# A change to a kernel

A Trainium2 kernel in raw Bass. Each change is traced through the code before it is run; then its result is given, and at the end why.

## The inputs

From the reference program:

~~~python
kernel_name = 'mk_gnn_preln_d1_gnn_r32_9c816e'
~~~

The reference program's inputs, by name, type and shape:

~~~text
x: float32 [3125, 128]
src: int32 [103125]
dst: int32 [103125]
edge_attr_16: float32 [103125, 16]
L0_gnn_W1: float32 [5, 256, 256]
L0_gnn_B1: float32 [5, 256]
L0_gnn_BNW: float32 [5, 256]
L0_gnn_BNB: float32 [5, 256]
L0_gnn_W2: float32 [5, 128, 256]
L0_gnn_B2: float32 [5, 128]
L0_gnn_EW: float32 [5, 128, 16]
L0_gnn_EB: float32 [5, 128]
~~~

## The kernel

This version passes the check below. Parts that the changes do not touch are left out, as marked.

~~~python
import concourse.bass as bass
from concourse import mybir
from contextlib import ExitStack
P = 128
N_NODES, D = 3125, 128
N_EDGES, EDGE_F = 103125, 16
HID = 2 * D
LAYERS = 5
EPS = 1e-5
NODE_TILES = -(-N_NODES // P)
LAST_ROWS = N_NODES - (NODE_TILES - 1) * P
REC = 1 + EDGE_F
GW = 3
SG = 6
SC = SG * GW
COLS = 25 * 7 * SC
STRIPS = COLS // SC
GROUPS = COLS // GW
CHUNKS = 7
CW = COLS // CHUNKS
CSTRIPS = CW // SC
WIN_G = P
WIN = 2 * P
STEP = 8
AW = NODE_TILES * GW
AP = AW + 1
SLOTS = 2
DST_SLOTS = 2
CNT_BANKS = 3
FIRSTS = -(-N_EDGES // WIN) - 1
LIN = (FIRSTS + 1) * WIN
PAIRS = LIN + WIN
FAR = 1 << 20
STRIPS0, GB = 10, 126
BLOCK0 = STRIPS0 * SG
BLOCKS = 1 + -(-(GROUPS - BLOCK0) // GB)
KEYG = BLOCK0 + (BLOCKS - 1) * GB
CHUNK_GROUPS = GROUPS // CHUNKS
OV = 2
KEYS = KEYG + OV * CHUNKS
ROW_TILES = 33
RUN = 11
TILES = ROW_TILES * NODE_TILES
STEPS = -(-(-(-N_EDGES // P)) // RUN)
DW = 40
# ... lines 46 to 51 stand in the diff
PAD_TILES = TILES + NODE_TILES
BATCHES = PAD_TILES // BATCH
UNITS = -(-NODE_TILES // 4)
UW = 4 * P
TERMS = 6
SK = TERMS * REC
PIECES = 2
UPPER = 64
LW = 504
# ... lines 61 to 65 left out
FIRST_UNITS = 4
# ... lines 67 to 71 left out
F32, BF16, FP16, I32 = mybir.dt.float32, mybir.dt.bfloat16, mybir.dt.float16, mybir.dt.int32
AX = mybir.AxisListType
W1A, W2T, B1, BNW, BNB, B2 = 0, 256, 512, 514, 516, 518
# ... lines 75 to 86 stand in the diff
SPARE_ROWS, LO_AT = 6, 2250
AGG0_AT, AGG0_SPAN = 68, 106
class Steps:
    def __init__(self, engine, sem, base=0):
        self.engine, self.sem, self.base, self.n = engine, sem, base, 0
    def then(self, ins):
        self.n += 1
        ins.then_inc(self.sem, 1)
        self.engine.wait_ge(self.sem, self.base + self.n)
def in_block(b):
    return BLOCK0 if b == 0 else GB
# ... lines 98 to 116 left out
def overflow_at(c):
    return OV_AT[c] + sum(at < OV_AT[c] for at in OV_AT)
def window_of(i, q):
# ... lines 120 to 125 stand in the diff
    return HALVES.index((c, h))
def ln_tiles(u, at):
    return range(2 * (u - at), min(2 * (u - at) + 2, NODE_TILES)) if at <= u else ()
# ... lines 129 to 135 stand in the diff
        def sem(name):
            return whole.enter_context(nc.semaphore(name))
        def sb(ctx, name, shape, dt):
            return ctx.enter_context(nc.sbuf_tensor(name, shape, dt))
        banks = [whole.enter_context(nc.psum_tensor(f"bank{i}", [P, 512], F32)) for i in range(8)]
        adj_t = sb(whole, "adj", [P, NODE_TILES * COLS], BF16)
# ... lines 142 to 145 left out
        agg0 = h1[:, 1, :]
        s6 = sb(whole, "edge_sums", [SK, COLS], BF16)
        cst = sb(whole, "const_rows", [P, C_COLS], F32)
        wp = sb(whole, "weights", [P, WP_COLS], F32)
        mp = h1[:, 0, COLS - MP_COLS:COLS]
        ident_pad = sb(whole, "ident", [P, 2 * SC + P], BF16)
        ident = ident_pad[:, SC:SC + P]
# ... lines 153 to 214 left out
        with ExitStack() as ctx:
# ... lines 216 to 228 left out
            ones = sb(ctx, "ones", [P, 1], F32)
# ... lines 230 to 246 left out
            lo_oh = [carve(PAIR * SG * P), h1[:, 1, LO_AT:LO_AT + PAIR * SG * P // 2].bitcast(BF16)]
            a_oh = [carve(PAIR * SG * AP) for _ in range(SLOTS)]
# ... lines 249 to 255 stand in the diff
            piece = agg0[0:SK, at:at + CW // 2].bitcast(BF16)
            at += CW // 2
            iota_d = agg0[:, at:at + DW]
            assert at + DW <= 4 * CW and LO_AT >= 5 * CW
            at = LO_AT + PAIR * SG * P // 2
            ov_st = agg0[:, at:at + OV * AW // 2].bitcast(BF16)
            assert at + OV * AW // 2 <= COLS
            words = adj_t[:, :].bitcast(I32).rearrange("p (k w) -> p k w", k=NODE_TILES)
# ... lines 264 to 285 left out
            def a_st(b):
                return adj[0:in_block(b), 2 * b + 1, STAGE + 5 * WIN_G:STAGE + 6 * WIN_G]
            def less_st(b):
                return wordsf[0:in_block(b), 2 * b + 1, s0:s0 + FIRSTS]
            def within_st(b):
                return wordsf[0:in_block(b), 2 * b + 1, s0 + WIN_G:s0 + WIN_G + WIN]
            first_i = words[:, 2 * BLOCKS, s0:s0 + FIRSTS]
# ... lines 293 to 298 stand in the diff
            tab = wordsf[:, :, TAB_AT // 2:TAB_AT // 2 + ROW_TILES]
            x_st = wordsf[:, :, X_AT // 2:X_AT // 2 + D]
            attr_i = wordsf[:, :, ATTR_AT // 2:ATTR_AT // 2 + ROW_TILES * REC]
# ... lines 302 to 309 left out
            s_lidx = sem("row_indices_made")
# ... lines 311 to 329 left out
            s_attr = [sem(f"attr_rows{m}_loaded") for m in range(len(ATTR_PARTS))]
            s_x = sem("x_loaded")
            s_zero = sem("x_pad_zeroed")
            s_diag_m = sem("piece_matrices_made")
            s_oh = sem("onehots_made")
# ... lines 335 to 340 stand in the diff
            s_stk = sem("stack_written")
            s_pc = sem("stack_piece_out")
# ... lines 343 to 358 left out
            cnt_ps, att_ps, stack_ps, agg0_ps = banks[0:CNT_BANKS], banks[3:5], banks[5], banks[6:8]
# ... lines 360 to 363 left out
            def equal(out, values, key, n, j):
                pairs = values[:, 0:n].rearrange("p (c t) -> p c t", t=2)
                return nc.vector.tensor_tensor(out.rearrange("p (j c t) -> p j c t", j=j, t=2),
                                               pairs.unsqueeze(1).to_broadcast([P, j, n // 2, 2]),
                                               key.unsqueeze(2).to_broadcast([P, j, n // 2, 2]), ALU.is_equal)
            def agg0_products(k, c, bank, stop):
                for s in pieces_of(k):
                    last = nc.tensor.matmul(bank[:, 0:CW], hp[:, k, s, :], adj[:, k, ds(c * CW, CW)],
# ... lines 372 to 378 stand in the diff
                                        skip_group_check=True)
            def stacked_out(out, w):
                return nc.scalar.activation(out, stack_ps[0:SK, 0:w], ACT.Identity, bias=cst[0:SK, PLUS1:PLUS1 + 1])
            with nc.Block() as block:
                @block.sync
                def _(sp):
                    sp.dma_start(first_i, first.partition_broadcast(P)).then_inc(s_first, 16)
                    at = 0
                    for h in range(2):
                        n = DST_ROWS[h] * ROW_TILES
                        sp.dma_start(dst_st(h), dst_win[:, at:at + n]).then_inc(s_dst, 16)
                        at += n
                    def attr_rows(m):
                        a, b = ATTR_PARTS[m]
                        sp.dma_start(attr_i[:, a:b, :],
                                     attr[:, a * ROW_TILES * REC:b * ROW_TILES * REC].rearrange(
# ... lines 395 to 400 stand in the diff
                    attr_rows(2)
                    sp.wait_ge(s_zero, 1)
# ... lines 403 to 408 left out
                    sp.dma_start(wp[:, :], wpack[0]).then_inc(l_wp, 16)
                    sp.dma_start(mp, mpack[0]).then_inc(l_mp, 16)
                    sp.wait_ge(s_start, BLOCKS)
# ... lines 412 to 435 left out
                def _(pool):
# ... lines 437 to 497 left out
                    for u in range(STRIPS):
                        if u == PICK_AT:
                            pool.wait_ge(s_step, 3 * SPARE_ROWS)
# ... lines 501 to 508 left out
                    pool.wait_ge(s_ov, OV * CHUNKS)
                @block.vector
                def _(dve):
# ... lines 512 to 517 stand in the diff
                        V.tensor_tensor(dst_oh[:, i % DST_SLOTS, :].rearrange("p (q w) -> p q w", q=RUN),
                                        iota_d.unsqueeze(1).to_broadcast([P, RUN, DW]),
                                        rel_d[:, k, t:t + RUN].unsqueeze(2).to_broadcast([P, RUN, DW]),
                                        ALU.is_equal).then_inc(s_doh, 1)
# ... lines 522 to 524 left out
                    def row_indices(a, b):
                        n = in_block(a)
                        V.tensor_copy(row_i[0:n, a:b], count1[0:n, a:b]).then_inc(s_lidx, 1)
# ... lines 528 to 603 left out
                    for u in range(STRIPS):
                        for c in range(CHUNKS):
                            if u == OV_AT[c]:
                                dve.wait_ge(s_kout, 2 * (BLOCKS + 1))
                                one_hots(overflow_batch(c), KEYG + c * OV, OV)
                        if u % PAIR == 0:
                            strips = min(PAIR, STRIPS - u)
                            dve.wait_ge(s_kout, 2 * (block_of(u + strips - 1) + 1))
                            one_hots(batch_at(u), SG * u, strips * SG)
                        if u + LEAD < STEPS:
                            dst_one_hots(u + LEAD)
                        if u == 0:
                            dve.wait_ge(l_c, 16)
                            dve.wait_ge(s_ident, 1)
# ... lines 618 to 623 stand in the diff
                            if u == keys_strip(b):
                                keys(b)
# ... lines 626 to 629 left out
                        if u == SHIFT_AT:
# ... lines 631 to 633 left out
                            V.tensor_tensor(ln_shift, ln_minus, ln_rstd, ALU.mult).then_inc(s_sh, 1)
# ... lines 635 to 659 left out
                    V.tensor_scalar(w1, w1, 1.0 / LN_SCALE, None, ALU.mult).then_inc(w1_scaled, 1)
# ... lines 661 to 668 left out
                def _(pe):
                    def transpose_keys(bank, at, st, n):
                        return nc.tensor.matmul(bank[:, at:at + n], st, ident[0:n, 0:n], start=(at == 0), stop=True,
# ... lines 672 to 680 stand in the diff
                        else:
                            for n, st in enumerate((ov_lo, ov_a)):
                                for i in range(OV):
                                    last = transpose_keys(bank, n * GB + i * CHUNKS, st[:, i * WIN_G:(i + 1) * WIN_G], CHUNKS)
                        last.then_inc(s_tr, 1)
                    def counts(n, batch, first, tiles, own=None):
# ... lines 687 to 691 left out
                        for g in range(tiles):
                            last = nc.tensor.matmul(cnt_ps[n % CNT_BANKS][:, g * AW:(g + 1) * AW], lo[:, g * P:(g + 1) * P],
                                                    a[:, g * AP:g * AP + AW], start=(g == 0), stop=True,
                                                    skip_group_check=True)
                        if own is not None:
                            to = cnt_ps[n % CNT_BANKS][:, 0:SG * AW].rearrange("p (g k m) -> p g k m", g=SG, m=GW)
                            for k in range(own * SC // P, min((own * SC + SC - 1) // P, NODE_TILES - 1) + 1):
                                at = SC + own * SC - k * P
                                last = nc.tensor.matmul(to[:, :, k, :], ident, ident_pad[:, at:at + SC], start=False, stop=True,
# ... lines 701 to 707 stand in the diff
                                pe.wait_ge(s_attr[m], 16)
                        for q in range(RUN):
                            t = (i % 3) * RUN + q
                            c0 = window_of(i, q)
                            for c in range(CHUNKS):
# ... lines 713 to 731 stand in the diff
                    for n in range(WARM_START):
                        nc.tensor.matmul(agg0_ps[1][:, 0:P], iota_lo[:, :], iota_lo[:, :], start=True, stop=True)
                    for i in range(LEAD):
                        attr_step(i)
                    transposes(0)
                    for u in range(STRIPS):
# ... lines 738 to 740 left out
                        for b in range(1, BLOCKS):
                            if u == keys_strip(b) + 1:
                                transposes(b)
                        if u == OV_KEYS_AT + 1:
                            transposes(BLOCKS)
# ... lines 746 to 751 stand in the diff
                                if c >= 1:
                                    pe.wait_ge(s_s6, c)
                                stack(CW).then_inc(s_stk, 1)
                            if u == step_strip(last_step(c)) + 4:
                                pe.wait_ge(s_diag_m, 1)
                                pe.wait_ge(s_pc, 2 * c + 1)
                                take_off(diag_a, CW).then_inc(s_stk, 1)
                            if u == step_strip(last_step(c)) + 6:
                                pe.wait_ge(s_pc, 2 * c + 2)
                                take_off(diag_b, CW).then_inc(s_stk, 1)
# ... lines 762 to 783 left out
                    for k in range(NODE_TILES):
# ... lines 785 to 788 left out
                        last = agg0_products(k, c, agg0_ps[c % 2], k == NODE_TILES - 1)
                    last.then_inc(s_agg0, 1)
                    for n in range(WARM_TAIL):
                        nc.tensor.matmul(att_ps[1][:, 0:CW], adj[:, 0, 0:P], adj[:, 0, 0:CW], start=True, stop=True)
                @block.scalar
                def _(act):
                    def keys_out(b):
# ... lines 796 to 810 stand in the diff
                    def high_piece(i):
                        act.wait_ge(s_y, min(4 * i + 4, NODE_TILES))
                        nc.scalar.activation(units(hp, i)[:, :, 0, :], units(x_st, i), ACT.Copy).then_inc(s_hi, 1)
                    def chunk_out(c):
# ... lines 815 to 817 left out
                        nc.scalar.activation(agg0[:, c * CW:(c + 1) * CW], agg0_ps[c % 2][:, 0:CW],
                                             ACT.Copy).then_inc(s_agg0_ev, 1)
                    keys_out(0)
                    for u in range(STRIPS):
                        for c in range(CHUNKS):
                            if u == OV_AT[c]:
                                n = overflow_at(c)
                                act.wait_ge(s_cnt, n + 1)
                                if c >= 1:
                                    act.wait_ge(s_ov, OV * c)
                                nc.scalar.activation(ov_st, cnt_ps[n % CNT_BANKS][:, 0:OV * AW],
                                                     ACT.Copy).then_inc(s_ev, 1)
# ... lines 830 to 835 stand in the diff
                        if u == OV_KEYS_AT + 1:
                            keys_out(BLOCKS)
                        for c in range(CHUNKS):
                            at = u - step_strip(last_step(c))
                            if at == 1:
# ... lines 841 to 847 stand in the diff
                                act.wait_ge(s_stk, 3 * c + 1)
                                stacked_out(piece, CW).then_inc(s_pc, 1)
                            if at == 5:
                                act.wait_ge(s_stk, 3 * c + 2)
                                stacked_out(piece, CW).then_inc(s_pc, 1)
                            if at == 7:
                                act.wait_ge(s_stk, 3 * c + 3)
                                stacked_out(s6[:, c * CW:(c + 1) * CW], CW).then_inc(s_s6, 1)
                        for k in ln_tiles(u, SUMS_AT):
                            if k == 0:
                                act.wait_ge(s_x, 32)
                            nc.scalar.activation(x_st[:, k, :], x_st[:, k, :], ACT.Copy, accum_out=ln_sum[:, k:k + 1]
                                                 ).then_inc(s_sum, 1)
                            if k == NODE_TILES - 1:
                                act.wait_ge(s_sum, NODE_TILES)
                                nc.scalar.activation(ln_minus, ln_sum, ACT.Copy, scale=-1.0 / D).then_inc(s_minus, 1)
# ... lines 864 to 869 stand in the diff
                                act.wait_ge(s_mv, NODE_TILES)
                                nc.scalar.activation(ln_sd, ln_sq, ACT.Sqrt, bias=cst[:, EPSC:EPSC + 1], scale=1.0 / D
# ... lines 872 to 919 left out
            with nc.If(general > 0):
                with nc.Block() as block:
# ... lines 922 to 991 left out
                    def _(pe):
                        def batch(u, t):
                            pe.wait_ge(s_goh, u * BATCHES + t + 1)
                            for g in range(SG):
                                for j in range(BATCH):
                                    n = g * BATCH + j
                                    nc.tensor.matmul(cnt_ps[0][:, g * AW:(g + 1) * AW], g_lo[:, j * P:(j + 1) * P],
                                                     g_a[:, n * AP:n * AP + AW], start=False, stop=True,
                                                     skip_group_check=True)
                            for j in range(BATCH):
                                last = nc.tensor.matmul(att_ps[0][0:REC, 0:SC], g_attr[:, j * REC:(j + 1) * REC],
                                                        g_dst[:, j * SC:(j + 1) * SC], start=False, stop=True,
                                                        skip_group_check=True)
                            last.then_inc(s_gcnt, 1)
                        pe.wait_ge(s_gset, 1)
                        with pe.Fori(0, STRIPS) as u:
                            nc.tensor.matmul(cnt_ps[0][:, 0:SG * AW], g_zero[:, 0:P], g_zero[:, 0:SG * AW], start=True, stop=True,
                                             skip_group_check=True)
                            nc.tensor.matmul(att_ps[0][:, 0:SC], g_zero[:, 0:P], g_zero[:, 0:SC], start=True, stop=True,
                                             skip_group_check=True)
# ... lines 1012 to 1018 stand in the diff
                            take_off(diag_b, SC).then_inc(s_gstack, 1)
# ... lines 1020 to 1023 left out
                        with pe.Fori(0, CHUNKS) as c:
                            nc.tensor.matmul(agg0_ps[0][:, 0:CW], g_zero[:, 0:P], g_zero[:, 0:CW], start=True, stop=True,
                                             skip_group_check=True)
                            def both(k, moving):
                                for s in pieces_of(0):
                                    last = nc.tensor.matmul(agg0_ps[0][:, 0:CW], hp[:, ds(k, 1), s, :].rearrange("p a f -> p (a f)"), moving,
# ... lines 1030 to 1034 left out
                            with pe.Fori(0, NODE_TILES - 1) as k:
                                both(k, adj[:, ds(k, 1), ds(c * CW, CW)].rearrange("p a c -> p (a c)"))
                                pe.wait_ge(s_gload, (c * NODE_TILES + k + 1) * 16)
                                both(k, rest_view(0, CW)).then_inc(s_gfree, 1)
                            single(adj[:, NODE_TILES - 1, ds(c * CW, CW)])
                            pe.wait_ge(s_gload, (c + 1) * (NODE_TILES * 16))
                            single(rest_view(0, CW)).then_inc(s_gfree, 1)
# ... lines 1042 to 1044 left out
                    @block.scalar
                    def _(act):
# ... lines 1047 to 1053 stand in the diff
                            stacked_out(piece[:, 0:SC], SC).then_inc(s_gpc, 1)
                            act.wait_ge(s_gstack, 3 * u + 3)
                            stacked_out(s6[:, ds(u * SC, SC)], SC).then_inc(s_gs6, 1)
                        with act.Fori(0, CHUNKS) as c:
                            act.wait_ge(s_gagg, c + 1)
                            nc.scalar.activation(agg0[:, ds(c * CW, CW)], agg0_ps[0][:, 0:CW], ACT.Copy).then_inc(s_gagg_ev, 1)
        with ExitStack() as ctx:
            tail = sb(ctx, "last_unit", [P, 2 * D], F32)
            uw = sb(ctx, "bound_parts", [P, HID], F32)
            mt = uw[0:SK, :]
            row = sb(ctx, "bound_row", [P, 4, D], F32)
            ones = sb(ctx, "ones2", [P, P], F32)
            stats = sb(ctx, "bn_stats", [P, 2, CHUNKS * 6], F32)
# ... lines 1067 to 1074 stand in the diff
            w1_ps = [banks[4:6], banks[6:8]]
            def w1_bank(c, h):
# ... lines 1077 to 1094 left out
            bn_ready = sem("bn_ready")
            relu_done = sem("relu_done")
            w2_done = sem("w2_done")
            t_done = sem("bias_added")
# ... lines 1099 to 1105 stand in the diff
                ((3, 0), (6, 0)),
                ((4, 0), (8, 0)),
# ... lines 1108 to 1131 left out
            with nc.Block() as block:
# ... lines 1133 to 1261 left out
                def _(act):
# ... lines 1263 to 1274 left out
                    def deviation(l, h):
                        act.wait_ge(mv_done, 2 * l + h + 1)
                        nc.scalar.activation(sd[:, h:h + 1], mv[:, h, 1:2], ACT.Sqrt, bias=cst[:, EPSC:EPSC + 1]).then_inc(sd_done, 1)
                    def relu(h, a, b):
                        v = h1[:, h, a:b]
                        nc.scalar.activation(v, v, ACT.Relu, bias=shift[:, h, 0:1], scale=scale[:, h:h + 1]).then_inc(relu_done, 1)
                    def relu_bank(c, h):
                        nc.scalar.activation(h1[:, h, columns(c)], w1_bank(c, h), ACT.Relu, bias=shift[:, h, 1:2],
                                             scale=scale[:, h:h + 1]).then_inc(relu_done, 1)
                    def high_piece(l, u):
                        act.wait_ge(t_done, l * UNITS + u + 1)
# ... lines 1286 to 1297 stand in the diff
                        relu_bank(4, 1)
                        if not final:
# ... lines 1300 to 1326 left out
                def _(dve):
                    V = nc.vector
                    def weights(l, final):
# ... lines 1330 to 1332 left out
                        V.tensor_scalar(w1, w1, inv[:, 0:1], None, ALU.mult).then_inc(w1_scaled, 1)
# ... lines 1334 to 1342 left out
                    def bn(l, h, steps):
                        one = slice(h, h + 1)
# ... lines 1345 to 1358 stand in the diff
                        V.tensor_scalar(v, v, 0.0, None, ALU.max).then_inc(dve_relu_done, 1)
# ... lines 1360 to 1370 stand in the diff
                        assert steps.n == BN_STEPS
                    def add_bias(l, u):
                        k, r = tiles_of(u), rows_of(u)
                        dve.wait_ge(w2_done, l * UNITS + u + 1)
                        V.tensor_tensor(unit_view(0, u), w2_view(u),
                                        wp[0:r, B2:B2 + D].unsqueeze(1).to_broadcast([r, k, D]), ALU.add).then_inc(t_done, 1)
                    def low_piece(l, u):
                        dve.wait_ge(hi_done, l * UNITS + u + 1)
                        low = hp_view(u, 1) if u < UNITS - 1 else half_of(1).unsqueeze(1)
                        V.scalar_tensor_tensor(low, unit_view(0, u), 0.0, hp_view(u, 0), ALU.max,
                                               ALU.subtract).then_inc(hp_done, 1)
# ... lines 1382 to 1413 left out
def kernel(x, src, dst, edge_attr_16, L0_gnn_W1, L0_gnn_B1, L0_gnn_BNW, L0_gnn_BNB, L0_gnn_W2, L0_gnn_B2,
# ... lines 1415 to 1427 left out
    attr = by_tile(rec, 0).reshape(P, PAD_TILES * REC)
# ... lines 1429 to 1432 left out
    dst_lin = np.ascontiguousarray(pair[:LIN, 1])
    far = np.full(ORDER * P + 1, FAR, np.int32)
    far[:N_EDGES] = np.asarray(dst)
    order = np.stack([far[p * ORDER:(p + 1) * ORDER + 1] for p in range(P)])
    tiles = np.array([window_of(t // RUN, t % RUN) + DW // 2 for t in range(TILES)], np.int32).repeat(P)
    tiles[:N_EDGES] = np.asarray(dst)
    dst_win = np.ascontiguousarray(tiles.reshape(TILES, P).T)
    first = np.ascontiguousarray(dst_lin[WIN::WIN].reshape(1, FIRSTS))
    w1, w2 = np.asarray(L0_gnn_W1), np.asarray(L0_gnn_W2)
    ew, eb = np.asarray(L0_gnn_EW), np.asarray(L0_gnn_EB)
    wpack = np.zeros((LAYERS, P, WP_COLS), np.float32)
    wpack[:, :, W1A:W1A + HID] = w1[:, :, :D].transpose(0, 2, 1)
    wpack[:, :, W2T:W2T + HID] = w2.transpose(0, 2, 1).reshape(LAYERS, 2, P, D).transpose(0, 2, 1, 3).reshape(LAYERS, P, HID)
    for at, v in ((B1, L0_gnn_B1), (BNW, L0_gnn_BNW), (BNB, L0_gnn_BNB)):
        wpack[:, :, at:at + 2] = np.asarray(v).reshape(LAYERS, 2, P).transpose(0, 2, 1)
    wpack[:, :, B2:B2 + D] = np.asarray(L0_gnn_B2)[:, None, :]
    mpack = np.zeros((LAYERS, P, MP_COLS), np.float32)
# ... lines 1450 to 1453 left out
    consts = np.zeros((P, C_COLS), np.float32)
    for t, (s_piece, m_piece) in enumerate(((0, 0), (0, 1), (0, 2), (1, 0), (1, 1), (2, 0))):
        rows = slice(t * REC, (t + 1) * REC)
        consts[t * REC, PLUS1] = 1.0
        consts[rows, S_A] = -1.0 if s_piece >= 1 else 0.0
# ... lines 1459 to 1471 stand in the diff
    out = nc.dram_tensor("out", (N_NODES, D), F32, kind="ExternalOutput").ap()
# ... lines 1473 to 1478 stand in the diff
~~~

## The check

Each version is built for the chip and then run in the instruction-level simulator with its race detector on. The run must end, and the outputs must be finite and agree with the reference within bounds. A version can fail by a data race, a semaphore race, a deadlock, NaN or inf, wrong values, a read of memory that it has not written, or a refusal by the build. The simulator fills memory that was never written with NaN and refuses most reads of bytes that still belong to an earlier tile. The race detector takes semaphore waits and drains, with what follows from them, as order. Queue order serves between TensorE's matmuls and transposes, except in the row-tile case below; on another engine it does not order a compute instruction's write after an earlier compute instruction's read, whatever the distance. It also counts as data races, when nothing orders them, two engines on one PSUM bank and 32-partition quadrant, reads included; two matmuls from different row tiles of one tiling mode into one bank and quadrant; and two Pool instructions in which different Q7 cores both read or both write the same 16 partitions, the cores being counted from each operand's start partition. A wait on an engine's compute instruction covers its earlier compute instructions. Most reads of SBUF or PSUM bytes last written under another tensor's name are refused, padding included.

## Change 1, to the kernel above

~~~diff
--- before.py
+++ after.py
@@ -46,6 +46,9 @@
 LEAD = 6
 ATTR_PARTS = ((0, 2), (2, 4), (4, 9), (9, 16), (16, 25))
 DST_ROWS = (13, 12)
+ACT_FIRST, ACT_STEPS, ACT_RUN = 18, 28, 4
+ACT_ROWS, MIDDLE = 2 * RUN + 1, DW // 2
+ACT_PARTS = RUN * ACT_STEPS // ACT_RUN
 ORDER = -(-N_EDGES // P)
 SELF_TILE = TILES
 BATCH = 5
@@ -75,12 +78,15 @@
 WP_COLS = 646
 W1B, EWB = 0, 256
 MP_COLS = 256 + SK
-PLUS1, S_A, S_B, M_A, M_B, EPSC, ZERO, STACK = 0, 1, 2, 3, 4, 5, 6, 8
+PLUS1, S_A, S_B, M_A, M_B, EPSC, ZERO, ACT_BASE, STACK = 0, 1, 2, 3, 4, 5, 6, 7, 7 + ACT_RUN
+GROUP_COLS = 32
+COL_GROUPS = P // GROUP_COLS
 C_COLS = STACK + SK
 ds = bass.ds
 STAGE, DST_AT, TAB_AT, X_AT, ATTR_AT = 616, 1640, 1706, 1772, 2028
 SUMS_AT, SQUARES_AT, SHIFT_AT, NORM_AT = 7, 20, 34, 36
 BOUNDS_TILE = 14
+KEYS_OUT_AT, KEYS_IN_AT = 3, 6
 PICK_AT, OV_KEYS_AT, CHECK_AT = 32, 45, 74
 PAIR = 2
 OV_AT = (56, 60, 74, 98, 124, 148, 170)
@@ -120,6 +126,11 @@
     return P * (i // 3) + 43 * (i % 3) + 4 * q - 17
 def last_step(c):
     return max(i for i in range(STEPS) if window_of(i, 0) < (c + 1) * CW)
+def act_index(i):
+    s, odd = divmod(i - ACT_FIRST, 2)
+    return s if not odd and 0 <= s < ACT_STEPS else None
+def vector_steps(i):
+    return sum(act_index(j) is None for j in range(i))
 def step_strip(i):
     return max(i - LEAD, 0)
 def half_at(c, h):
@@ -129,7 +140,8 @@
 def agg0_steps(u):
     n = CHUNKS * NODE_TILES - NODE_TILES
     return [(j // NODE_TILES, j % NODE_TILES) for j in range(n) if AGG0_AT + j * AGG0_SPAN // n == u]
-def gin_program(nc, x, first, dst_lin, pair_lin, order, dst_win, src, dst, attr, consts, wpack, mpack, out, rest_dram, starts, picks):
+def gin_program(nc, x, first, dst_lin, pair_lin, order, dst_win, src, dst, attr, consts, wpack, mpack, dst_act, pattern, ones_row, out,
+                rest_dram, starts, picks, keys_dram):
     assert COLS % CHUNKS == 0 and CW % SC == 0 and CHUNKS % 2 == 1 and UNITS % 2 == 1
     assert SG * AW <= 512 and PAD_TILES % BATCH == 0 and TILES * P >= N_EDGES and STEPS * RUN <= TILES
     with ExitStack() as whole:
@@ -249,7 +261,7 @@
             key_lo = carve(KEYS * 2).rearrange("p (g t) -> p g t", t=2)
             uw0, row0 = lo_oh[0][:, 0:2 * HID].bitcast(F32), lo_oh[0][:, 2 * HID:2 * HID + 8 * D].bitcast(F32).rearrange("p (n f) -> p n f", n=4)
             ab0, ub0 = a_oh[0][:, 0:8].bitcast(F32), a_oh[0][:, 8:12].bitcast(F32)
-            sums = agg0[0:REC, 0:CW]
+            sums = agg0[:, 0:CW]
             at = CW
             dst_oh = agg0[:, at:at + DST_SLOTS * RUN * DW].rearrange("p (b x) -> p b x", b=DST_SLOTS)
             at += DST_SLOTS * RUN * DW
@@ -293,6 +305,20 @@
             assert 2 * BLOCKS + 3 <= 21 and max(FIRSTS, 2 * WIN_G + WIN) <= 512 and STAGE + 1024 <= DST_AT
             def dst_st(h):
                 return words[:, 2 * BLOCKS + 1 + h, s0:s0 + DST_ROWS[h] * ROW_TILES]
+            half = adj_t[:, :].bitcast(FP16).rearrange("p (k c) -> p k c", k=NODE_TILES)
+            win_dst = words[0:ACT_PARTS, 21, s0:s0 + ACT_RUN * P]
+            win_key = half[0:ACT_PARTS, 22, STAGE:STAGE + ACT_RUN * P]
+            win_square = half[0:ACT_PARTS, 22, STAGE + ACT_RUN * P:STAGE + 2 * ACT_RUN * P]
+            windows = half[0:ACT_ROWS, 2 * BLOCKS, STAGE + 1024 - RUN * DW:STAGE + 1024]
+            LONG, SHORT, SHORT_AT = 8, 3, STAGE + 1024 - 3 * P
+            def key_row(s):
+                if s < 2 * LONG:
+                    return half[0:ACT_ROWS, 2 * BLOCKS + 1 + s // LONG, STAGE + s % LONG * P:STAGE + (s % LONG + 1) * P]
+                r, at = divmod(s - 2 * LONG, SHORT)
+                return half[0:ACT_ROWS, r, SHORT_AT + at * P:SHORT_AT + (at + 1) * P]
+            long_rows = half[:, 2 * BLOCKS + 1:2 * BLOCKS + 3, STAGE:STAGE + LONG * P]
+            short_rows = half[:, 0:(ACT_STEPS - 2 * LONG) // SHORT, SHORT_AT:SHORT_AT + SHORT * P]
+            assert ACT_PARTS <= P and (ACT_STEPS - 2 * LONG) % SHORT == 0 and (ACT_STEPS - 2 * LONG) // SHORT <= 4
             def squares(k):
                 return adj[:, 21 + k // 8, STAGE + k % 8 * D:STAGE + (k % 8 + 1) * D]
             rel_d = wordsf[:, :, DST_AT // 2:DST_AT // 2 + ROW_TILES]
@@ -335,6 +361,12 @@
             s_cnt = sem("tiles_counted")
             s_ev = sem("counts_evacuated")
             s_doh = sem("dst_onehots_made")
+            s_win = sem("act_windows_loaded")
+            s_keys = sem("act_keys_made")
+            s_kst = sem("act_keys_stored")
+            s_kld = sem("act_keys_loaded")
+            s_dist = sem("distances_made")
+            s_aoh = sem("act_onehots_made")
             s_step = sem("attr_step_summed")
             s_att = sem("attr_chunk_summed")
             s_sums = sem("attr_chunk_out")
@@ -372,7 +404,10 @@
                                             start=(k == 0 and s == 0), stop=stop and s == pieces_of(k)[-1])
                 return last
             def stack(w):
-                return nc.tensor.matmul(stack_ps[0:SK, 0:w], cst[0:REC, STACK:STACK + SK], sums[:, 0:w],
+                return nc.tensor.matmul(stack_ps[0:SK, 0:w], cst[:, STACK:STACK + SK], sums[:, 0:w],
+                                        start=True, stop=True, skip_group_check=True)
+            def stack_general(w):
+                return nc.tensor.matmul(stack_ps[0:SK, 0:w], cst[0:REC, STACK:STACK + SK], sums[0:REC, 0:w],
                                         start=True, stop=True, skip_group_check=True)
             def take_off(diag, w):
                 return nc.tensor.matmul(stack_ps[0:SK, 0:w], diag[:, :], piece[:, 0:w], start=False, stop=True,
@@ -395,6 +430,7 @@
                                          "p (k x) -> p k x", k=b - a)).then_inc(s_attr[m], 16)
                     attr_rows(0)
                     sp.dma_start(cst[:, :], consts).then_inc(l_c, 16)
+                    sp.dma_start(win_dst, dst_act).then_inc(s_win, 16)
                     sp.wait_ge(s_row[0], 16)
                     attr_rows(1)
                     sp.wait_ge(s_pair[0], 16)
@@ -512,6 +548,8 @@
                     V = nc.vector
                     steps = Steps(dve, s_chain)
                     def dst_one_hots(i):
+                        if act_index(i) is not None:
+                            return
                         if i >= DST_SLOTS:
                             dve.wait_ge(s_step, i - DST_SLOTS + 1)
                         k, t = i // 3, (i % 3) * RUN
@@ -618,6 +656,13 @@
                             V.tensor_scalar(diag_a[:, :], ident[0:SK, 0:SK], cst[0:SK, S_A:S_A + 1], None, ALU.mult)
                             V.tensor_scalar(diag_b[:, :], ident[0:SK, 0:SK], cst[0:SK, S_B:S_B + 1], None,
                                             ALU.mult).then_inc(s_diag_m, 1)
+                        if u == 1:
+                            dve.wait_ge(s_win, 16)
+                            for j in range(ACT_RUN):
+                                last = V.tensor_scalar(win_key[:, j * P:(j + 1) * P], win_dst[:, j * P:(j + 1) * P],
+                                                       cst[0:ACT_PARTS, ACT_BASE + j:ACT_BASE + j + 1], None, ALU.subtract)
+                            steps.then(last)
+                            V.tensor_tensor(win_square, win_key, win_key, ALU.mult).then_inc(s_keys, 1)
                         for b in range(1, BLOCKS):
                             if u == starts_strip(b):
                                 block_starts(b)
@@ -672,9 +717,9 @@
                                                 skip_group_check=True)
                     def transposes(b):
                         pe.wait_ge(s_key, 2 * b + 2)
-                        if b >= 2:
-                            pe.wait_ge(s_kout, 2 * b - 2)
-                        bank = agg0_ps[b % 2]
+                        if b >= 1:
+                            pe.wait_ge(s_kout, 2 * b)
+                        bank = agg0_ps[0]
                         if b < BLOCKS:
                             transpose_keys(bank, 0, lo_st(b), in_block(b))
                             last = transpose_keys(bank, GB, a_st(b), in_block(b))
@@ -701,7 +746,10 @@
                                                         skip_group_check=True)
                         last.then_inc(s_cnt, 1)
                     def attr_step(i):
-                        pe.wait_ge(s_doh, i + 1)
+                        if act_index(i) is None:
+                            pe.wait_ge(s_doh, vector_steps(i) + 1)
+                        else:
+                            pe.wait_ge(s_aoh, act_index(i) + 1)
                         k = i // 3
                         for m, (a, _) in enumerate(ATTR_PARTS):
                             if i == 3 * a:
@@ -713,19 +761,30 @@
                                 a, b = max(c0, c * CW), min(c0 + DW, (c + 1) * CW)
                                 if a >= b:
                                     continue
-                                opens = c not in begun
-                                if opens:
+                                g = (i * RUN + q) % COL_GROUPS
+                                if c not in begun:
                                     begun.add(c)
                                     if c >= 2:
                                         pe.wait_ge(s_sums, c - 1)
-                                last = nc.tensor.matmul(att_ps[c % 2][0:REC, a - c * CW:b - c * CW],
+                                    nc.tensor.matmul(att_ps[c % 2][:, 0:CW], ident, ident_pad[:, 0:1].to_broadcast([P, CW]),
+                                                     start=True, stop=True, skip_group_check=True)
+                                last = nc.tensor.matmul(att_ps[c % 2][g * GROUP_COLS:g * GROUP_COLS + REC, a - c * CW:b - c * CW],
                                                         attr_i[:, k, t * REC:(t + 1) * REC],
                                                         dst_oh[:, i % DST_SLOTS, q * DW + a - c0:q * DW + b - c0],
-                                                        start=opens, stop=True, skip_group_check=True)
+                                                        start=False, stop=True, skip_group_check=True)
                         last.then_inc(s_step, 1)
                         for c in range(CHUNKS):
                             if i == last_step(c):
                                 pe.sem_inc(s_att, 1)
+                    def distances(s):
+                        if s == 0:
+                            pe.wait_ge(s_kld, 64)
+                        if s == 2 * LONG:
+                            pe.wait_ge(s_kld, 112)
+                        if s >= 1:
+                            pe.wait_ge(s_aoh, s)
+                        nc.tensor.matmul(agg0_ps[1][:, 0:RUN * DW], key_row(s), windows, start=True, stop=True,
+                                         skip_group_check=True).then_inc(s_dist, 1)
                     begun = set()
                     pe.wait_ge(s_ident, 1)
                     pe.wait_ge(s_iota, 1)
@@ -746,6 +805,8 @@
                         counts(strip_at(u), batch_at(u), u % PAIR * SG, SG, u)
                         if u + LEAD < STEPS:
                             attr_step(u + LEAD)
+                        if act_index(u + LEAD + 1) is not None:
+                            distances(act_index(u + LEAD + 1))
                         for c in range(CHUNKS):
                             if u == step_strip(last_step(c)) + 2:
                                 pe.wait_ge(s_sums, c + 1)
@@ -796,15 +857,25 @@
                         act.wait_ge(s_tr, b + 1)
                         for n, out in enumerate((key_lo, key_a)):
                             if b < BLOCKS:
-                                src_ps = agg0_ps[b % 2][:, n * GB:n * GB + in_block(b)]
+                                src_ps = agg0_ps[0][:, n * GB:n * GB + in_block(b)]
                                 nc.scalar.activation(out[:, base_of(b):base_of(b) + in_block(b)],
                                                      src_ps.unsqueeze(2).to_broadcast([P, in_block(b), 2]),
                                                      ACT.Copy).then_inc(s_kout, 1)
                             else:
-                                src_ps = agg0_ps[b % 2][:, n * GB:n * GB + OV * CHUNKS].rearrange("p (i c) -> p c i", i=OV)
+                                src_ps = agg0_ps[0][:, n * GB:n * GB + OV * CHUNKS].rearrange("p (i c) -> p c i", i=OV)
                                 nc.scalar.activation(out[:, KEYG:KEYG + OV * CHUNKS].rearrange("p (c i) t -> p c i t", i=OV),
                                                      src_ps.unsqueeze(3).to_broadcast([P, CHUNKS, OV, 2]),
                                                      ACT.Copy).then_inc(s_kout, 1)
+                    def act_one_hots(i):
+                        act.wait_ge(s_dist, act_index(i) + 1)
+                        act.wait_ge(s_step, i - DST_SLOTS + 1)
+                        nc.scalar.activation(dst_oh[:, i % DST_SLOTS, :], agg0_ps[1][:, 0:RUN * DW], ACT.Relu).then_inc(s_aoh, 1)
+                    def load_keys(rows, a, b, k):
+                        for m in range(2):
+                            act.dma_start(rows[m * RUN:(m + 1) * RUN], keys_dram[m][:, a * P:b * P].rearrange("q (k x) -> q k x", k=k)
+                                          ).then_inc(s_kld, 16)
+                        act.dma_start(rows[2 * RUN:ACT_ROWS], ones_row[:, a * P:b * P].rearrange("q (k x) -> q k x", k=k)
+                                      ).then_inc(s_kld, 16)
                     def normalise(k):
                         nc.scalar.activation(x_st[:, k, :], x_st[:, k, :], ACT.Relu, bias=ln_shift[:, k:k + 1],
                                              scale=ln_rstd[:, k:k + 1]).then_inc(s_y, 1)
@@ -830,6 +901,19 @@
                         n = strip_at(u)
                         act.wait_ge(s_cnt, n + 1)
                         nc.scalar.activation(out_view(u), bank_view(n % CNT_BANKS), ACT.Copy).then_inc(s_ev, 1)
+                        if act_index(u + LEAD + 1) is not None:
+                            act_one_hots(u + LEAD + 1)
+                        if u == KEYS_OUT_AT:
+                            act.wait_ge(s_keys, 1)
+                            act.wait_ge(s_lidx, 3)
+                            for m, part in enumerate((win_key, win_square)):
+                                act.dma_start(keys_dram[m].rearrange("q (a x) -> (q a) x", x=ACT_RUN * P), part).then_inc(s_kst, 16)
+                            act.dma_start(windows, pattern).then_inc(s_kld, 16)
+                        if u == KEYS_IN_AT:
+                            act.wait_ge(s_kst, 32)
+                            load_keys(long_rows, 0, 2 * LONG, 2)
+                            act.wait_ge(s_key, 4)
+                            load_keys(short_rows, 2 * LONG, ACT_STEPS, (ACT_STEPS - 2 * LONG) // SHORT)
                         for b in range(1, BLOCKS):
                             if u == keys_strip(b) + 1:
                                 keys_out(b)
@@ -841,7 +925,7 @@
                                 act.wait_ge(s_att, c + 1)
                                 if c >= 1:
                                     act.wait_ge(s_stk, 3 * c - 2)
-                                nc.scalar.activation(sums, att_ps[c % 2][0:REC, 0:CW], ACT.Copy).then_inc(s_sums, 1)
+                                nc.scalar.activation(sums, att_ps[c % 2][:, 0:CW], ACT.Copy).then_inc(s_sums, 1)
                             if at == 3:
                                 if c == 0:
                                     act.wait_ge(l_c, 16)
@@ -864,6 +948,7 @@
                         for k in ln_tiles(u, SQUARES_AT):
                             if k == 0:
                                 act.wait_ge(s_minus, 1)
+                                act.wait_ge(s_kst, 32)
                             nc.scalar.activation(squares(k), x_st[:, k, :], ACT.Square, bias=ln_minus[:, k:k + 1],
                                                  accum_out=ln_sq[:, k:k + 1]).then_inc(s_mv, 1)
                             if k == NODE_TILES - 1:
@@ -1012,7 +1097,7 @@
                             with pe.Fori(0, BATCHES) as t:
                                 batch(u, t)
                             pe.wait_ge(s_gev, u + 1)
-                            stack(SC).then_inc(s_gstack, 1)
+                            stack_general(SC).then_inc(s_gstack, 1)
                             pe.wait_ge(s_gpc, 2 * u + 1)
                             take_off(diag_a, SC).then_inc(s_gstack, 1)
                             pe.wait_ge(s_gpc, 2 * u + 2)
@@ -1047,7 +1132,7 @@
                         with act.Fori(0, STRIPS) as u:
                             act.wait_ge(s_gcnt, (u + 1) * BATCHES)
                             nc.scalar.activation(out_view(u), bank_view(0), ACT.Copy)
-                            nc.scalar.activation(sums[:, 0:SC], att_ps[0][0:REC, 0:SC], ACT.Copy).then_inc(s_gev, 1)
+                            nc.scalar.activation(sums[0:REC, 0:SC], att_ps[0][0:REC, 0:SC], ACT.Copy).then_inc(s_gev, 1)
                             act.wait_ge(s_gstack, 3 * u + 1)
                             stacked_out(piece[:, 0:SC], SC).then_inc(s_gpc, 1)
                             act.wait_ge(s_gstack, 3 * u + 2)
@@ -1067,8 +1152,8 @@
             small = sb(ctx, "bn_small", [P, 28], F32)
             mv = small[:, 0:4].rearrange("p (h s) -> p h s", h=2)
             ab = small[:, 4:8]
-            sd, rstd, scale, ub = (small[:, a:a + 2] for a in range(8, 16, 2))
-            means, ms, shift = (small[:, a:a + 4].rearrange("p (h s) -> p h s", h=2) for a in range(16, 28, 4))
+            sd, rstd, scale, ub, minus_w = (small[:, a:a + 2] for a in range(8, 18, 2))
+            minus, shift = (small[:, a:a + 4].rearrange("p (h s) -> p h s", h=2) for a in range(20, 28, 4))
             x_res = hp_t[:, 0:2 * NODE_TILES * D].bitcast(F32).rearrange("p (k f) -> p k f", k=NODE_TILES)
             agg_ps, edge_ps, bound_ps = (banks[3], banks[0]), banks[1], banks[2]
             w2_ps = banks[0:FIRST_UNITS]
@@ -1099,7 +1184,7 @@
             hi_done = sem("high_piece_done")
             o_done = sem("out_added")
             o_st = sem("out_stored")
-            BN_STEPS = 8
+            BN_STEPS = 7
             RELU_WAITS = (
                 ((1, 0), (5, 0)),
                 ((2, 0), (0, 1)),
@@ -1286,12 +1371,12 @@
                         nc.scalar.activation(hp_view(u, 0), unit_view(0, u), ACT.Relu).then_inc(hi_done, 1)
                     def normalise(l, final):
                         deviation(l, 0)
-                        act.wait_ge(bn_ready, 2 * l + 1)
+                        act.wait_ge(bn_ready, 4 * l + 2)
                         for u in range(3):
                             relu(0, u * UW, (u + 1) * UW)
                         deviation(l, 1)
                         relu(0, 3 * UW, 4 * UW)
-                        act.wait_ge(bn_ready, 2 * l + 2)
+                        act.wait_ge(bn_ready, 4 * l + 4)
                         relu(1, 0, UW)
                         relu(1, 2 * UW, 3 * UW)
                         relu(1, 3 * UW, LATE * LW)
@@ -1345,14 +1430,15 @@
                         dve.wait_ge(st_done, l * len(HALVES) + half_at(CHUNKS - 1, h) + 1)
                         V.bn_aggr(mv[:, h, :], stats[:, h, :]).then_inc(mv_done, 1)
                         dve.wait_ge(mv_done, 2 * l + h + 1)
-                        V.tensor_tensor(means[:, h, 0:1], mv[:, h, 0:1], wp[:, B1 + h:B1 + h + 1], ALU.add)
-                        V.tensor_copy(means[:, h, 1:2], mv[:, h, 0:1])
+                        V.scalar_tensor_tensor(minus[:, h, 0:1], mv[:, h, 0:1], wp[:, B1 + h:B1 + h + 1], minus_w[:, one], ALU.add,
+                                               ALU.mult)
+                        steps.then(V.tensor_tensor(minus[:, h, 1:2], mv[:, h, 0:1], minus_w[:, one], ALU.mult))
                         dve.wait_ge(sd_done, 2 * l + h + 1)
                         steps.then(V.reciprocal(rstd[:, one], sd[:, one]))
-                        steps.then(V.tensor_tensor(scale[:, one], rstd[:, one], wp[:, BNW + h:BNW + h + 1], ALU.mult))
-                        steps.then(V.tensor_tensor(ms[:, h, :], means[:, h, :], scale[:, one].to_broadcast([P, 2]), ALU.mult))
-                        V.tensor_tensor(shift[:, h, :], wp[:, BNB + h:BNB + h + 1].to_broadcast([P, 2]), ms[:, h, :],
-                                        ALU.subtract).then_inc(bn_ready, 1)
+                        V.tensor_tensor(scale[:, one], rstd[:, one], wp[:, BNW + h:BNW + h + 1], ALU.mult).then_inc(bn_ready, 1)
+                        V.scalar_tensor_tensor(shift[:, h, :], minus[:, h, :], rstd[:, one],
+                                               wp[:, BNB + h:BNB + h + 1].to_broadcast([P, 2]), ALU.mult,
+                                               ALU.add).then_inc(bn_ready, 1)
                     def relu(l, h, a, b, steps):
                         v = h1[:, h, a:b]
                         steps.then(V.tensor_scalar(v, v, scale[:, h:h + 1], shift[:, h, 0:1], ALU.mult, ALU.add))
@@ -1360,11 +1446,12 @@
                     def normalise(l):
                         steps = Steps(dve, bn_c, l * BN_STEPS)
                         dve.wait_ge(l_c, 16)
+                        steps.then(V.tensor_scalar(minus_w, wp[:, BNW:BNW + 2], -1.0, None, ALU.mult))
                         for h in range(2):
                             for c in range(LATE, CHUNKS):
                                 statistics(l, c, h)
                             bn(l, h, steps)
-                        dve.wait_ge(bn_ready, 2 * l + 2)
+                        dve.wait_ge(bn_ready, 4 * l + 4)
                         dve.wait_ge(h1_ev, (l + 1) * EVICTED)
                         relu(l, 1, UW, 2 * UW, steps)
                         relu(l, 0, 4 * UW, (LATE + 1) * LW, steps)
@@ -1459,13 +1546,27 @@
         consts[rows, S_B] = -1.0 if s_piece >= 2 else 0.0
         consts[rows, M_A] = -1.0 if m_piece >= 1 else 0.0
         consts[rows, M_B] = -1.0 if m_piece >= 2 else 0.0
-        consts[0:REC, STACK + t * REC:STACK + (t + 1) * REC] = np.eye(REC)
+        for g in range(COL_GROUPS):
+            consts[g * GROUP_COLS:g * GROUP_COLS + REC, STACK + t * REC:STACK + (t + 1) * REC] = np.eye(REC)
     consts[:, EPSC] = EPS
+    act_steps = [ACT_FIRST + 2 * n for n in range(ACT_STEPS)]
+    own_dst = tiles.reshape(TILES, P)
+    dst_act = np.stack([np.concatenate([own_dst[i * RUN + q] for i in act_steps[a * ACT_RUN:(a + 1) * ACT_RUN]])
+                        for q in range(RUN) for a in range(ACT_STEPS // ACT_RUN)])
+    for q in range(RUN):
+        for n, i in enumerate(act_steps):
+            consts[q * (ACT_STEPS // ACT_RUN) + n // ACT_RUN, ACT_BASE + n % ACT_RUN] = window_of(i, q) + MIDDLE
+    column = np.arange(DW) - MIDDLE
+    pattern = np.zeros((ACT_ROWS, RUN, DW), np.float16)
+    for q in range(RUN):
+        pattern[q, q], pattern[RUN + q, q] = 2 * column, -1.0
+    pattern[2 * RUN] = 1 - column * column
     arrays = {
         "x": np.ascontiguousarray(x), "first": first, "dst_lin": dst_lin, "pair": pair, "order": order,
         "dst_win": dst_win,
         "src": by_tile(src, 0, np.arange(N_NODES)),
         "dst": by_tile(dst, -1, np.arange(N_NODES)), "attr": attr, "consts": consts, "wpack": wpack, "mpack": mpack,
+        "dst_act": dst_act, "pattern": pattern.reshape(ACT_ROWS, RUN * DW), "ones_row": np.ones((1, ACT_STEPS * P), np.float16),
     }
     nc = bacc.Bacc("TRN2", target_bir_lowering=False, num_devices=1)
     ins = [nc.dram_tensor(n, a.shape, mybir.dt.from_np(a.dtype), kind="ExternalInput").ap() for n, a in arrays.items()]
@@ -1473,6 +1574,7 @@
     def scratch(name, shape, dt):
         return nc.dram_tensor(name, shape, dt, kind="Internal").ap()
     gin_program(nc, *ins, out, scratch("rest_dram", (P, NODE_TILES * COLS), BF16),
-                scratch("starts", (KEYG,), I32), scratch("picks", (OV * CHUNKS,), I32))
+                scratch("starts", (KEYG,), I32), scratch("picks", (OV * CHUNKS,), I32),
+                scratch("keys_dram", (2, RUN, ACT_STEPS * P), FP16))
     r = run_bass_kernel_spmd(nc, [arrays], core_ids=[0])
     return r.results[0]["out"]
~~~

### Trace

1. Hunks, in order.
 - Constants: ACT_FIRST 18, ACT_STEPS 28, ACT_RUN 4, so ACT_ROWS = 23 and ACT_PARTS = 77.
 - Columns: ACT_BASE 7..10 and STACK 11 in `cst`; four 32-partition column groups; KEYS_OUT_AT 3, KEYS_IN_AT 6.
 - Helpers `act_index` and `vector_steps`; new DRAM arguments.
 - `sums` grows from 17 to 128 partitions of agg0[:, 0:450].
 - Views: `win_dst` (adj tile 21), `win_key`/`win_square` (22), `windows` (18), long key rows (19, 20), short key rows (0..3).
 - Semaphores s_win, s_keys, s_kst, s_kld, s_dist, s_aoh.
 - `stack` reads 128 rows; `stack_general` reads 17.
 - SP loads `win_dst`; Vector skips some one-hots and makes keys at u=1.
 - Transposes use only agg0_ps[0]; `attr_step` spreads over column groups with a zeroing opener; `distances` uses agg0_ps[1].
 - Scalar makes the skipped one-hots, stores and reloads keys, and waits s_kst before `squares`.
 - Batch-norm shift is rewritten; bn_ready goes from 2 to 4 per layer. Host arrays follow.

2. `act_index`: i=18 gives 0, 20 gives 1, 72 gives 27; 73 is odd, so Vector. Scalar steps always use slot 0. `attr_step(19)` waits s_doh >= vector_steps(19)+1 = 19. Vector made steps 0..17 and 19, which is 19 increments. Step 73 waits 46, and 74-28 = 46. These counts close.

3. Slot reuse: at u=11 Scalar handles i=18 and waits s_step >= 17, so steps 0..16 are read out, step 16 being slot 0's last user. `attr_step(18)` waits s_aoh >= 1. `distances(s)` waits s_aoh >= s before rewriting agg0_ps[1]. At u=11 the Tensor engine issues counts, attr_step(17) and distances(0), all before Scalar needs s_dist 1. No cycle. The last distance is at u=65; agg0 products start at 68.

4. Transposes: `pe.wait_ge(s_kout, 2 * b)` needs keys_out(b-1), which Scalar issues before it needs transpose b. For b=9 it needs 18, from keys_out(8); transposes(9) already needs s_key 20, which follows all nine blocks. One bank is enough.

5. Column groups: does accumulation lose bits? The opener writes 128 partitions by 450 columns with start=True, multiplying ident by one broadcast column. The Trainium skill (PSUM) says that clears and sets the bits over the quadrants written, so later start=False matmuls add. Outputs start at partition 0, 32, 64 or 96 with 17 rows, which are legal column tiles; different column tiles may share a bank. Rows 17..31 of each group hold zeros if the broadcast column is zero. The write of ident_pad column 0 is left out. `consts` repeats the identity at each group, so `stack` sums the four groups.

6. Distance arithmetic: 2·key·col - key² + 1 - col² = 1 - (key-col)². ReLU gives 1 on equality and 0 otherwise. In-window keys are in [-20, 19] and squares are at most 400, exact in fp16. Output is [128, 440], below 512. Row q·7+a of `dst_act` matches the consts row and the "q (a x) -> (q a) x" view: 77 rows of 512.

7. Placement against adjacency output: strip u writes columns 18u onward. `windows` holds 1200..1639, and strip 66 writes 1188..1205. The last read is at u=65, and the strip-66 copy waits for a later count, so it closes. Short rows start at 1256, reached by strip 69. Long row s=8 at 616 is read at u=27; strip 34 reaches it later. `squares` overwrites tiles 21 and 22 from strip 20, after s_kst 32.

8. Short rows against earlier staging: `a_st(1)` is tile 3, columns 1256..1383. Short row r=3 is the same tile from 1256. The load waits only `act.wait_ge(s_key, 4)`, which says Vector wrote `a_st(1)`, not that transposes(1) has read it. If keys_out(1) ran before u=6, its wait s_tr >= 2 orders the read. `keys_strip` is left out, so this stays a possible data race.

9. Key loads. The pattern DMA increments s_kld by 16; `load_keys(long_rows, ...)` issues three more, and `load_keys(short_rows, ...)` another three. The total is 16+48+48 = 112. Distances waits:
 `if s == 0: pe.wait_ge(s_kld, 64)` and at s=16 `pe.wait_ge(s_kld, 112)`.
Can 64 mean something other than pattern plus long rows? Between the two load_keys calls stands only a wait on s_key, which says nothing about the long loads having landed. All six loads may be in flight together. Pattern plus two long loads plus one short load also reaches 64, and so does a mixture of single increments. The Trainium skill (DMA: Bandwidth & Descriptors) says DMAs issued from one engine do not complete in order, and that two DMAs in flight on one semaphore let an early wait pass on the later DMA's increments. So the first wait can be met by different increments, and the read of `key_row(0)` is not ordered after its load. No other printed wait on the Tensor engine supplies that order before u=43. The 112 wait is the full total and closes.

10. Store and reload: both stores wait s_keys 1; the reload waits s_kst 32, the full total of two DMAs, so DRAM order closes. `windows` overlaps `first_i` (tile 18) and waits s_lidx 3; the number of row-index calls is left out.

11. Batch norm: minus_w = -BNW; minus = -(mean+B1)·BNW and -mean·BNW; shift = minus·rstd + BNB, matching the old value. `steps` counts 1 + 2·2 in bn plus relu steps; the fold removes two and adds one per head plus one shared: 8-4+2+1 = 7, matching BN_STEPS. The chained step after `minus` also covers its first column. bn_ready is 2 per head, so waits 4l+2 and 4l+4 follow. `small` columns: minus_w 16..17, minus 20..23, shift 24..27; disjoint.

12. Ranking: the partial wait s_kld >= 64 out of 112, with all loads unordered, is visible in printed lines on every schedule where short loads do not wait for long ones. The staging race of step 8 depends on an omitted strip number. The forecast is a semaphore race at that wait, tempered by whether loads on one queue count as ordered in the detector.

Verdict before the run: it fails with a semaphore race (chance of passing: 36 in 100).

### Result

The version failed with a semaphore race.

~~~text
SemaphoreRace: PE (I-1526) waits for semaphore $164 act_keys_loaded >= 64, which can be met by Activation (I-4321) (incremented it to 16), Activation (I-4334) (incremented it to 32), Activation (I-4335) (incremented it to 48), Activation (I-4336) (incremented it to 64) and also by Activation (I-4336) (incremented it to 64), Activation (I-4338) (incremented it to 80), Activation (I-4339) (incremented it to 96), Activation (I-4340) (incremented it to 112): on hardware the wait may pass after either.
~~~

## Trying a fix

Step 9 found it: PE I-1526 waits for 64 on act_keys_loaded; Activation I-4338 to I-4340, the short rows, can supply counts meant from I-4321 and I-4334 to I-4336. Short loads need their own count and, for step 8's likely staging race, issue after keys_out(1).

~~~diff
--- before.py
+++ after.py
@@ -366,4 +366,5 @@
             s_kst = sem("act_keys_stored")
             s_kld = sem("act_keys_loaded")
+            s_kshort = sem("act_short_keys_loaded")
             s_dist = sem("distances_made")
             s_aoh = sem("act_onehots_made")
@@ -781,5 +782,5 @@
                             pe.wait_ge(s_kld, 64)
                         if s == 2 * LONG:
-                            pe.wait_ge(s_kld, 112)
+                            pe.wait_ge(s_kshort, 48)
                         if s >= 1:
                             pe.wait_ge(s_aoh, s)
@@ -871,10 +872,10 @@
                         act.wait_ge(s_step, i - DST_SLOTS + 1)
                         nc.scalar.activation(dst_oh[:, i % DST_SLOTS, :], agg0_ps[1][:, 0:RUN * DW], ACT.Relu).then_inc(s_aoh, 1)
-                    def load_keys(rows, a, b, k):
+                    def load_keys(rows, a, b, k, loaded):
                         for m in range(2):
                             act.dma_start(rows[m * RUN:(m + 1) * RUN], keys_dram[m][:, a * P:b * P].rearrange("q (k x) -> q k x", k=k)
-                                          ).then_inc(s_kld, 16)
+                                          ).then_inc(loaded, 16)
                         act.dma_start(rows[2 * RUN:ACT_ROWS], ones_row[:, a * P:b * P].rearrange("q (k x) -> q k x", k=k)
-                                      ).then_inc(s_kld, 16)
+                                      ).then_inc(loaded, 16)
                     def normalise(k):
                         nc.scalar.activation(x_st[:, k, :], x_st[:, k, :], ACT.Relu, bias=ln_shift[:, k:k + 1],
@@ -912,7 +913,8 @@
                         if u == KEYS_IN_AT:
                             act.wait_ge(s_kst, 32)
-                            load_keys(long_rows, 0, 2 * LONG, 2)
+                            load_keys(long_rows, 0, 2 * LONG, 2, s_kld)
+                        if u == STRIPS0:
                             act.wait_ge(s_key, 4)
-                            load_keys(short_rows, 2 * LONG, ACT_STEPS, (ACT_STEPS - 2 * LONG) // SHORT)
+                            load_keys(short_rows, 2 * LONG, ACT_STEPS, (ACT_STEPS - 2 * LONG) // SHORT, s_kshort)
                         for b in range(1, BLOCKS):
                             if u == keys_strip(b) + 1:
~~~

Pattern plus long rows make exactly 64 on s_kld, and short rows make exactly 48 on s_kshort, so both waits need full totals. At u = 10 Vector needs s_kout 4 first, so keys_out(1) and its s_tr wait precede the short loads; distances(16) comes only at u = 43. Remaining risks are one more semaphore, staging in left-out lines, and a hidden fault in the column groups. Chance of passing: 72 in 100.

The patched version passed the check.

The run confirms that separate totals, 64 on `s_kld` and 48 on `s_kshort`, cure the fault; it was not run on a chip. Moving the short loads to `u == STRIPS0` rests on left-out lines (`keys_strip`, `block_of`, the waits in `counts`). No run tested that hunk alone or shows that its order is needed, and it gives up issuing those loads at `KEYS_IN_AT`.

## Why change 1 failed

The deciding rule is in the DMA page of the Trainium skill: DMAs of one issuing engine do not complete first in, first out, and two in flight on one semaphore let a partial wait pass early. Before the change Vector made all these one-hots, and for them the Tensor engine waited on `s_doh`, not on a load of key rows. The same page shows stale data on trn2 from such sharing, so a chip could read key rows or `windows` before they land; that harm was not run here.

The trace in hindsight. The forecast was right, and step 9 decided it.

Step 11's count holds: the printed old `bn` chains three steps per head (`rstd`, `scale`, `ms`) and the new one two (`minus`, `rstd`), so per head two go and one comes, and `minus_w` adds one shared step: 8-4+2+1 = 7.

Step 8's possible race on the short rows rested on the unprinted `keys_strip`. The patched version issues those loads later, so its pass does not settle whether the first place was safe. Step 5 left the content of `ident_pad` column 0 open and step 10 the number of row-index calls; the passing check meets no fault from either.

To carry over. When several DMAs in flight raise one semaphore, check that every wait on it is for the total of every DMA that may have been issued by then, or that later DMAs are issued only after that wait's DMAs have completed; where neither holds, give the later DMAs their own semaphore.
